# A change to a kernel

A Trainium2 kernel in Tile for eight cores. Each change is traced through the code before it is run; then its result is given, and at the end why.

## The inputs

From the reference program:

~~~python
kernel_name = 'mk_prb_d2_jaxref_r8_97765e'
~~~

The reference program's inputs, by name, type and shape, before any split over the cores:

~~~text
L0_attn_x: bfloat16 [4, 1024, 128]
L0_attn_wq: bfloat16 [128, 128]
L0_attn_aq: bfloat16 [16, 128]
L0_attn_bq: bfloat16 [128, 16]
L0_attn_wk: bfloat16 [128, 128]
L0_attn_ak: bfloat16 [16, 128]
L0_attn_bk: bfloat16 [128, 16]
L0_attn_wv: bfloat16 [128, 128]
L0_attn_av: bfloat16 [16, 128]
L0_attn_bv: bfloat16 [128, 16]
L0_attn_wo: bfloat16 [128, 128]
L0_attn_ao: bfloat16 [16, 128]
L0_attn_bo: bfloat16 [128, 16]
L0_ffn_Wr: bfloat16 [128, 8]
L0_ffn_W1: bfloat16 [8, 128, 512]
L0_ffn_W2: bfloat16 [8, 512, 128]
L0_ffn_W3: bfloat16 [8, 128, 512]
L1_attn_W: bfloat16 [768, 128]
L1_attn_b: bfloat16 [768]
L1_attn_Wd: bfloat16 [128, 256]
L1_ffn_gate_w: bfloat16 [128, 8]
L1_ffn_gate_b: bfloat16 [8]
L1_ffn_w1: bfloat16 [8, 128, 512]
L1_ffn_b1: bfloat16 [8, 512]
L1_ffn_w2: bfloat16 [8, 512, 128]
L1_ffn_b2: bfloat16 [8, 128]
~~~

## The kernel

This version passes the check below. Parts that the changes do not touch are left out, as marked.

~~~python
import concourse.bass as bass
from concourse import mybir
from concourse.masks import make_identity
AF = mybir.ActivationFunctionType
ALU = mybir.AluOpType
BF = mybir.dt.bfloat16
F32 = mybir.dt.float32
U32 = mybir.dt.uint32
AX = mybir.AxisListType
ET = mybir.EngineType
GROUPS = [
    [(0, 0, 512)],
    [(1, 0, 448), (7, 448, 64)],
    [(2, 0, 384), (6, 384, 128)],
    [(3, 0, 320), (5, 320, 192)],
    [(4, 0, 256)],
]
def input_shard_spec():
    return {"L0_attn_x": (("core_a", "core_b"), None, None)}
def kernel(tc, ins, outs):
    nc = tc.nc
    V, S, G, T = nc.vector, nc.scalar, nc.gpsimd, nc.tensor
    with tc.sbuf_pool(name="cst", bufs=1) as cst, tc.sbuf_pool(name="wk", bufs=2) as wk:
        _body(tc, nc, V, S, G, T, cst, wk, ins, outs)
def _body(tc, nc, V, S, G, T, cst, wk, ins, outs):
    ins = {k: v[tuple(slice(None) for _ in v.shape)] for k, v in ins.items()}
    def sb(name, shape, dt=F32):
        return cst.tile(list(shape), dt, name=name)
# ... lines 29 to 42 left out
    def ld_w(i):
        n = "kqvo"[i]
        ld(out=w4[:, i, :], in_=ins["L0_attn_w" + n])
        ld(out=b4[:, i, :], in_=ins["L0_attn_b" + n])
        ld(out=a4[:, i, :], in_=ins["L0_attn_a" + n])
    def ld_w13(e, n):
        ld(out=W1[:, e:e + n], in_=ins["L0_ffn_W1"][e:e + n].rearrange("e d f -> d e f"))
        ld(out=W3[:, e:e + n], in_=ins["L0_ffn_W3"][e:e + n].rearrange("e d f -> d e f"))
# ... lines 51 to 75 left out
    id_f = sb("id_f", [128, 128])
    make_identity(nc, id_f[:])
    id_b = sb("id_b", [128, 128], BF)
# ... lines 79 to 81 left out
    G.affine_select(out=msk2[:], in_=msk2[:], pattern=[[64, 2], [1, 64]], compare_op=ALU.is_ge, fill=0.0, base=0, channel_multiplier=-1)
    iota8 = sb("iota8", [128, 8])
    G.iota(iota8[:], pattern=[[1, 8]], base=0, channel_multiplier=0, allow_small_or_imprecise_dtypes=True)
    ones_f = sb("ones_f", [128, 1])
    G.memset(ones_f[:], 1.0)
    perm = sb("perm", [128, 2, 128], BF)
    kmask = sb("kmask", [128, 4])
    msk = sb("msk", [128, 1, 64], BF)
    C = sb("C", [128, 2, 17])
    def ln_rs(mv, rs):
        V.tensor_scalar(out=rs, in0=mv, scalar1=1e-5, scalar2=None, op0=ALU.add)
        S.activation(rs, rs, AF.Ln)
        S.activation(rs, rs, AF.Exp, scale=-0.5)
    def ln_apply(eng, out, x, m, r):
        eng.tensor_scalar(out=out, in0=x, scalar1=m, scalar2=r, op0=ALU.subtract, op1=ALU.mult)
    def router(lg, x32, wr, name, bias=None, eps=False, use_tanh=False):
        l = sb(name + "l", [128, 4, 8])
        if bias is None:
# ... lines 100 to 107 left out
        V.tensor_tensor(out=ex[:], in0=mx[:], in1=mx[:, :, 0:1].broadcast_to([128, 4, 8]), op=ALU.subtract)
# ... lines 109 to 129 left out
        V.tensor_tensor(out=den[:], in0=ex[:, :, 0:1], in1=ex[:, :, 1:2], op=ALU.add)
# ... lines 131 to 136 left out
        V.tensor_tensor(out=w[:], in0=ex[:, :, 0:2], in1=den[:].broadcast_to([128, 4, 2]), op=ALU.mult)
        for k, t in ((0, cb), (1, cb2)):
            V.tensor_tensor(out=t[:], in0=t[:], in1=w[:, :, k:k + 1].broadcast_to([128, 4, 8]), op=ALU.mult)
        V.tensor_tensor(out=cb[:], in0=cb[:], in1=cb2[:], op=ALU.add)
        yield cb
    cbd = nc.dram_tensor("cbd", [8, 512], F32)
    with tc.manual_schedule(engines={ET.Activation, ET.PE, ET.DVE, ET.Pool, ET.SP}):
# ... lines 144 to 146 left out
        V.reduce_sum(out=kmask[:], in_=id_f[:].rearrange("p (i j d) -> p j i d", j=4, d=8), axis=AX.XY)
# ... lines 148 to 156 left out
        with tc.psum_pool(name="ps", bufs=1) as ps:
            def bank(name, shape=(128, 512), dt=F32):
                return ps.tile(list(shape), dt, name=name, tag="hg", bufs=3)
            def bank2(name, shape=(128, 2, 512), dt=F32):
                return ps.tile(list(shape), dt, name=name, tag="sc", bufs=2)
            def bankc(name, shape=(128, 512), dt=F32):
                return ps.tile(list(shape), dt, name=name, tag="cy")
            wmt = [bankc("wm")]
            def warm(n):
                for _ in range(n):
                    T.matmul(wmt[0][:, 0:128], lhsT=id_b[:], rhs=id_b[:], start=True, stop=True)
            bT = sb("bT", [16, 4, 128], BF)
            WT = sb("WT", [128, 4, 128], BF)
            fold_t = []
            def fold_a(lo, hi, ev):
                bt = bank("bt", (16, 4, 128), BF)
                fold_t.append(bt)
                for i in range(lo, hi):
                    T.transpose(bt[:, i, :], b4[:, i, :], id_b[:])
                ev(bT[:, lo:hi], bt[:, lo:hi])
            def fold_b(lo, hi, ev):
                wt = bank("wt", (128, 4, 128))
                for i in range(lo, hi):
                    T.matmul(wt[:, i, :], lhsT=w4[:, i, :], rhs=id_b[:], start=True, stop=False)
                    T.matmul(wt[:, i, :], lhsT=a4[:, i, :], rhs=bT[:, i, :], start=False, stop=True)
                ev(WT[:, lo:hi], wt[:, lo:hi])
            def s_16th(o, i):
                S.activation(o, i, AF.Copy, scale=1.0 / 16)
            def v_16th(o, i):
                V.tensor_scalar(out=o, in0=i, scalar1=1.0 / 16, scalar2=None, op0=ALU.mult)
            st = sb("st", [128, 8, 6])
            mva = sb("mva", [128, 8, 2])
            rsa = sb("rsa", [128, 8, 1])
            nmr = sb("nmr", [128, 8, 1])
            xna = sb("xna", [128, 8, 128], BF)
            xaT = sb("xaT", [128, 2, 512], BF)
            pta = [bank2("pta%d" % h, (128, 4, 128), BF) for h in range(2)]
            warm(16)
            fold_a(0, 2, lambda o, i: None)
            for h in range(2):
                lo, hi = 4 * h, 4 * h + 4
# ... lines 198 to 211 left out
            for c in range(2, 8):
                ln_apply(V, xna[:, c, :], x_all[:, c, :], mva[:, c, 0:1], rsa[:, c, :])
            for h in range(2):
                for c in range(4):
                    T.transpose(pta[h][:, c, :], xna[:, 4 * h + c, :], id_b[:])
                V.tensor_copy(xaT[:, h, :].rearrange("d (p c) -> d c p", c=4), pta[h][:])
                warm(3)
            xo16 = sb("xo16", [128, 512], BF)
            KT = sb("KT", [128, 1024], BF)
            KTm = sb("KTm", [128, 4, 1024], BF)
            def kview(t, h):
                return t.rearrange("d (m h r) -> d m h r", h=2, r=64)[:, :, h, :]
# ... lines 224 to 230 left out
            QT = sb("QT", [128, 512], BF)
# ... lines 232 to 235 left out
            V.tensor_copy(kview(KT[:], 1), pks[1])
            V.tensor_copy(xo16[:].unsqueeze(1), xaT[:, bass.ds(h_v, 1), :])
            xoc16 = sb("xoc16", [128, 4, 128], BF)
            xoc = xoc16[:].rearrange("d c p -> d (c p)")
            warm(6)
            steps = [(j, gi, i2) for j in range(4) for gi in range(5) for i2 in range(2)]
            NS = len(steps)
            sct, Pt, cur = {}, {}, {}
            def score(s):
                j, gi, i2 = steps[s]
                sc = bank2("scr")
                for kb, off, n in GROUPS[gi]:
                    for k in range(2):
                        i = 2 * i2 + k
                        T.matmul(sc[:, k, off:off + n], lhsT=KTm[32 * i:32 * i + 32, j, 128 * kb:128 * kb + 128], rhs=QT[32 * i:32 * i + 32, 512 - n:512], start=True, stop=True)
                sct[s] = sc
            def expo(s):
                j, gi, i2 = steps[s]
                if i2 == 0:
                    Pt[(j, gi)] = wk.tile([128, 4, 512], BF, name="P", tag="P", bufs=7)
                P = Pt[(j, gi)]
                wid = GROUPS[gi][-1][1] + GROUPS[gi][-1][2]
                S.activation(P[:, 2 * i2:2 * i2 + 2, 0:wid], sct.pop(s)[:, :, 0:wid], AF.Exp, bias=-25.0, scale=1.0 / 8.0 ** 0.5)
                if i2 == 1:
                    eng = V if s == NS - 1 else G
                    for kb, off, n in GROUPS[gi]:
                        eng.tensor_tensor(out=P[:, :, off:off + 64], in0=P[:, :, off:off + 64], in1=msk[:].broadcast_to([128, 4, 64]), op=ALU.mult)
            cds = []
            def pv_group(q):
                j, gi = divmod(q, 5)
                P = Pt.pop((j, gi))
                first, last = gi == 0 and j != 1, gi == 4 and j != 0
                if first:
                    cur["ctx"] = bankc("ctx")
                ctx = cur["ctx"]
                for kb, off, n in GROUPS[gi]:
                    for i in range(4):
                        T.matmul(ctx[32 * i:32 * i + 32, 512 - n:512], lhsT=vaug[:, kb, j, i, :], rhs=P[:, i, off:off + n], start=first, stop=last, skip_group_check=True)
                if last and j < 3:
                    cd = sb("cd%d" % (j // 2), [128, 512])
                    V.tensor_copy(cd[:], ctx[:])
                    cds.append(cd)
                elif last:
                    V.tensor_tensor(out=cds[1][:], in0=cds[1][:], in1=ctx[:], op=ALU.add)
            hts, acs, xcs, cBs = {}, {}, {}, {}
            def xc_load(e):
                cBs[e] = wk.tile([128, 512], F32, name="cB", tag="cB", bufs=4)
                nc.sync.dma_start(out=cBs[e][:], in_=cbd[e:e + 1, :].partition_broadcast(128).rearrange("p o l -> p (o l)"))
            def xc(e):
                xcs[e] = sb("xc%d" % e, [128, 512], BF)
                G.tensor_tensor(out=xcs[e][:], in0=xo32[:].rearrange("d c p -> d (c p)"), in1=cBs.pop(e)[:], op=ALU.mult)
                if e + 4 < 8:
                    xc_load(e + 4)
            def ffn_ph(b):
                e, f = divmod(b, 4)
                ph = bank("ph")
                T.matmul(ph[:], lhsT=W1[:, e, f::4], rhs=xoc, start=True, stop=True)
                t = wk.tile([128, 512], F32, name="t", tag="f32", bufs=3)
                S.activation(t[:], ph[:], AF.Tanh, scale=0.5)
                u = wk.tile([128, 512], F32, name="u", tag="uu", bufs=6)
                V.scalar_tensor_tensor(out=u[:], in0=t[:], scalar=1.0, in1=ph[:], op0=ALU.add, op1=ALU.mult)
                hts[b] = u
            def ffn_pg(b):
                e, f = divmod(b, 4)
                pg = bank("pg")
                T.matmul(pg[:], lhsT=W3[:, e, f::4], rhs=xcs[e][:], start=True, stop=True)
                ac = wk.tile([128, 512], BF, name="ac", tag="ac", bufs=18)
                V.tensor_tensor(out=ac[:], in0=hts.pop(b)[:], in1=pg[:], op=ALU.mult)
                acs[b] = ac
            def ffn_y(b, y, first, last):
                e, f = divmod(b, 4)
                ac = acs.pop(b)
                for c in range(4):
                    T.matmul(y[:, c, :], lhsT=ac[:, 128 * c:128 * c + 128], rhs=W2[:, e, f, :], start=first and c == 0, stop=last and c == 3, skip_group_check=True)
# ... lines 310 to 317 left out
            Wo = sb("Wo", [128, 2, 128], BF)
            y_sb = sb("y_sb", [128, 4, 128])
            cns, st8 = [], {}
            def own():
                V.tensor_copy(x_own[:], x_all[:, bass.ds(4 * h_v, 4), :])
                V.tensor_copy(mvo[:], mva[:, bass.ds(4 * h_v, 4), 0:1])
                V.tensor_copy(rso[:], rsa[:, bass.ds(4 * h_v, 4), :])
                for c in range(4):
                    ln_apply(V, xn[:, c, :], x_own[:, c, :], mvo[:, c, :], rso[:, c, :])
                V.tensor_copy(wr[:], wr_b[:])
                V.tensor_copy(xoc16[:], xo16[:].rearrange("d (p c) -> d c p", c=4))
            def own_T():
                pt = bank("pt", (128, 4, 128))
                for c in range(4):
                    T.transpose(pt[:, c, :], xn[:, c, :], id_f[:])
                V.tensor_copy(xo32[:], pt[:])
            def values(n):
                pv = bank("pv", (128, 4, 128))
                for k in range(4):
                    kb = 4 * n + k
                    for h in range(2):
                        T.matmul(pv[64 * h:64 * h + 64, k, :], lhsT=xaT[:, h, 64 * kb:64 * kb + 64], rhs=WT[:, 2, :], start=True, stop=True)
                pvr = pv[:].rearrange("p k (i j d) -> p k i j d", j=4, d=8)
                for j in range(4):
                    o = 16 * (j % 2)
                    V.tensor_copy(vaug[:, 4 * n:4 * n + 4, j, :, o:o + 8], pvr[:, :, :, j, :])
            def ktm(j):
                V.tensor_scalar(out=KTm[:, j, :], in0=KT[:], scalar1=kmask[:, j:j + 1], scalar2=None, op0=ALU.mult)
            def logits0(lo, hi):
                if lo == 0:
                    st8["lg"] = bank("lgt", (128, 4, 8))
                for c in range(lo, hi):
                    T.matmul(st8["lg"][:, c, :], lhsT=xo32[:, c, :], rhs=wr[:, 0, :], start=True, stop=True)
                if hi == 4:
                    st8["r"] = router(st8["lg"], xo32, wr[:, 0, :], "r0")
                    next(st8["r"])
            def load_u():
                for e in range(0, 8, 4):
                    ld(out=U1[:, e:e + 4], in_=ins["L1_ffn_w1"][e:e + 4].rearrange("e d f -> d e f"))
                    ld(out=U2[:, e:e + 4], in_=ins["L1_ffn_w2"][e:e + 4].rearrange("e (p b) d -> p e b d", b=4))
            def router_act():
                next(st8["r"])
            def router_end():
                st8["cb"] = next(st8["r"])
            def combine_bcast():
                cbT_p = bank("cbT_p", (8, 4, 128))
                for c in range(4):
                    T.transpose(cbT_p[:, c, :], st8["cb"][:, c, :], id_f[:])
                cbT0 = sb("cbT0", [8, 4, 128])
                V.tensor_scalar(out=cbT0[:], in0=cbT_p[:], scalar1=0.5, scalar2=None, op0=ALU.mult)
                nc.sync.dma_start(out=cbd[:, :], in_=cbT0[:].rearrange("e c p -> e (c p)"))
                for e in range(4):
                    xc_load(e)
            def l1_wg():
                wgp = bank("wgp", (128, 6, 128), BF)
                for k in range(6):
                    T.transpose(wgp[:, k, :], wg[:, k, :], id_b[:])
                V.tensor_copy(WgT[:], wgp[:])
            def l1_wd():
                wdp = bank("wdp", (128, 2, 128), BF)
                for k in range(2):
                    T.transpose(wdp[:, k, :], wd[:, 128 * k:128 * k + 128], id_b[:])
                V.tensor_scalar(out=WdT[:], in0=wdp[:], scalar1=0.5, scalar2=None, op0=ALU.mult)
            def out_weights():
                wop = bank("wop", (128, 2, 128))
                for k in range(2):
                    T.matmul(wop[:, k, :], lhsT=perm[:, k, :], rhs=WT[:, 3, :], start=True, stop=True)
                V.tensor_copy(Wo[:], wop[:])
            def norm_a(k):
                dt_ = bank("dt_", (128, 4, 8))
                for c in range(4):
                    T.matmul(dt_[:, c, :], lhsT=cds[k][:, c::4], rhs=id_f[:, 8::16], start=True, stop=True)
                rd = wk.tile([128, 4, 8], F32, name="rd", tag="rd")
                V.reciprocal(rd[:], dt_[:])
                st8["rd%d" % k] = dt_
                rdx = wk.tile([128, 4, 8, 16], F32, name="rdx", tag="f32", bufs=3)
                V.tensor_copy(rdx[:], rd[:].unsqueeze(3).broadcast_to([128, 4, 8, 16]))
                st8["rdx%d" % k] = rdx
            good = sb("good", [128, 2, 32])
            gsum = sb("gsum", [128, 1])
            nok = sb("nok", [1, 1], mybir.dt.int32)
            def check_a(k):
                d = st8["rd%d" % k][:].rearrange("p c e -> p (c e)")
                V.tensor_scalar(out=good[:, k, :], in0=d, scalar1=1e30, scalar2=None, op0=ALU.is_le)
                V.scalar_tensor_tensor(out=good[:, k, :], in0=d, scalar=1e-25, in1=good[:, k, :], op0=ALU.is_ge, op1=ALU.mult)
            def check_b():
                V.reduce_sum(out=gsum[:], in_=good[:].rearrange("p k e -> p (k e)"), axis=AX.X)
                cnt = bankc("cnt", (1, 1))
                T.matmul(cnt[:], lhsT=gsum[:], rhs=ones_f[:], start=True, stop=True)
                V.tensor_copy(nok[:], cnt[:])
                st8["n_ok"] = nc.values_load(nok[:], min_val=0, max_val=8192)
            def norm_b(k):
                rb = bank("rb")
                for c in range(4):
                    T.matmul(rb[:, 128 * c:128 * c + 128], lhsT=st8["rdx%d" % k][:, c].rearrange("p a r -> p (a r)"), rhs=id_f[:], start=True, stop=True)
                cn = sb("cn%d" % len(cns), [128, 4, 128], BF)
                V.tensor_tensor(out=cn[:], in0=cds[k][:].rearrange("k (p c) -> k c p", c=4), in1=rb[:].rearrange("k (c p) -> k c p", c=4), op=ALU.mult)
                cns.append(cn)
            def out_proj(k, y, last):
                for c in range(4):
                    T.matmul(y[:, c, :], lhsT=cns[k][:, c, :], rhs=Wo[:, k, :], start=False, stop=last and c == 3, skip_group_check=True)
            def l1_consts():
                V.tensor_scalar(out=bgh[:], in0=bg_b[:], scalar1=0.5, scalar2=None, op0=ALU.mult)
                V.tensor_scalar(out=bgp[:], in0=bg_b[:], scalar1=0.5, scalar2=None, op0=ALU.add)
                V.tensor_copy(gbf[:], gb_b[:])
                V.tensor_copy(b1f[:], b1_b[:])
                V.memset(C[:], 1.0)
            bgh = sb("bgh", [128, 6])
            bgp = sb("bgp", [128, 6])
            gbf = sb("gbf", [128, 8])
            b1f = sb("b1f", [128, 8, 4])
            fill = {
                1: [lambda: values(0)],
                2: [own_T, lambda: values(1)],
                3: [lambda: logits0(0, 2)],
                4: [lambda: logits0(2, 4)],
                5: [lambda: ktm(1)],
                6: [router_act, router_end],
                8: [combine_bcast],
                9: [load_u, lambda: ktm(2)],
                16: [lambda: ktm(3)],
                17: [lambda: fold_a(3, 4, v_16th)],
                18: [lambda: fold_b(3, 4, V.tensor_copy)],
                19: [out_weights],
                21: [l1_wg],
                22: [l1_wd],
                23: [l1_consts],
                26: [lambda: norm_a(0)],
                27: [lambda: check_a(0)],
                29: [lambda: norm_b(0)],
            }
            def exact_attention():
                one = bass.ds
                def pt_(shape, name):
                    return wk.tile(list(shape), F32, name=name, tag="P", bufs=7)
                qt2 = sb("qt2", [128, 2, 4])
                G.iota(qt2[:], pattern=[[64, 2], [256, 4]], base=0, channel_multiplier=1, allow_small_or_imprecise_dtypes=True)
                G.tensor_scalar(out=qt2[64:128], in0=qt2[64:128], scalar1=64.0, scalar2=None, op0=ALU.add)
                qt = sb("qt", [128, 4])
                V.tensor_copy(qt[:].unsqueeze(1), qt2[:, one(h_v, 1), :])
# ... lines 458 to 461 left out
                qk = wk.tile([128, 512], F32, name="qk", tag="cB", bufs=4)
# ... lines 463 to 466 left out
                mxf = mx[:].rearrange("q c j i -> q (c j) i")
                ma = pt_([128, 1024], "ma")
                ss = pt_([128, 1024], "ss")
                Qc = wk.tile([128, 128], BF, name="Qc", tag="ac", bufs=18)
                Kc = wk.tile([128, 1024], BF, name="Kc", tag="uu", bufs=6)
                with tc.For_i(0, 16) as qj:
                    qc, j = qj // 4, qj % 4
                    V.tensor_copy(Qc[:], QT[:, one(qc * 128, 128)])
                    V.tensor_copy(Kc[:].unsqueeze(1), KTm[:, one(j, 1), :])
                    V.tensor_scalar(out=ma[:], in0=kt[:], scalar1=qt[:, one(qc, 1)], scalar2=-1e30, op0=ALU.is_gt, op1=ALU.mult)
# ... lines 477 to 487 left out
                zz = wk.tile([128, 128], BF, name="zz", tag="ac", bufs=18)
                V.memset(zz[:], 0.0)
                Z = wk.tile([128, 4, 128], BF, name="Z", tag="ac", bufs=18)
                q2 = wk.tile([128, 512], BF, name="q2", tag="ac", bufs=18)
                k2 = wk.tile([128, 1024], BF, name="k2", tag="uu", bufs=6)
                ecd = pt_([128, 2, 512], "ecd")
                V.memset(ecd[:], 0.0)
                kk = wk.tile([128, 128], BF, name="kk", tag="ac", bufs=18)
                vv = wk.tile([128, 4, 32], BF, name="vv", tag="ac", bufs=18)
                keep = sb("keep", [128, 4])
                V.tensor_scalar(out=keep[:], in0=kmask[:], scalar1=-1.0, scalar2=1.0, op0=ALU.mult, op1=ALU.add)
                P = wk.tile([128, 4, 512], BF, name="P", tag="P", bufs=7)
                se = wk.tile([128, 512], F32, name="se", tag="f32", bufs=3)
                mk = wk.tile([128, 1, 512], BF, name="mk", tag="ac", bufs=18)
                with tc.For_i(0, 4) as j:
# ... lines 503 to 513 left out
                    with tc.For_i(0, 8) as kb:
# ... lines 515 to 523 left out
                        for i in range(4):
                            T.matmul(ctx[32 * i:32 * i + 32, :], lhsT=vv[:, i, :], rhs=P[:, i, :], start=False, stop=False, skip_group_check=True)
                    V.tensor_tensor(out=ecd[:, one(j // 2, 1), :], in0=ecd[:, one(j // 2, 1), :], in1=ctx[:].unsqueeze(1), op=ALU.add)
                for k in range(2):
                    V.tensor_copy(cds[k][:], ecd[:, k, :])
                    norm_a(k)
                    norm_b(k)
                for k in range(2):
                    for c in range(4):
                        T.matmul(yl[:, c, :], lhsT=cns[2 + k][:, c, :], rhs=Wo[:, k, :], start=k == 0 and c == 0, stop=k == 1 and c == 3, skip_group_check=True)
                V.tensor_tensor(out=yl[:], in0=yl[:], in1=ysv[:], op=ALU.add)
            F0, P0 = 9, 14
            PV = {4 + 2 * q: [q] for q in range(10)}
            PV.update({28: [10], 29: [11], 30: [12], 31: [13], 32: [14], 37: [15, 16], 38: [17], 39: [18]})
            WIN = ((23, 27, 2), (33, 36, 2))
            nb, ng, ny, win = 0, 0, 0, None
            fold_a(2, 3, v_16th)
            score(0)
            fold_b(2, 3, V.tensor_copy)
            own()
            for s in range(NS):
                if s + 1 < NS:
                    score(s + 1)
                expo(s)
                for f in fill.get(s, []):
                    f()
                if s < 4:
                    warm(6)
                if 12 <= s < 20:
                    xc(s - 12)
                if s >= F0 and nb < 32:
                    ffn_ph(nb)
                    nb += 1
                for q in PV.get(s, []):
                    pv_group(q)
                for n, (lo, hi, k) in enumerate(WIN):
                    if s == lo:
                        win = bankc("yw", (128, 4, 128))
                        first_y = ny
                    if lo <= s <= hi:
                        for i in range(k):
                            if ny < ng:
                                ffn_y(ny, win, ny == first_y, False)
                                ny += 1
                    if s == hi:
                        V.tensor_tensor(out=y_sb[:], in0=y_sb[:] if n else x_own[:], in1=win[:], op=ALU.add)
                if s >= P0:
                    for _ in range(2 if s % 3 == 2 else 1):
                        if ng < nb:
                            ffn_pg(ng)
                            ng += 1
            yl = bank2("yl", (128, 4, 128))
            for c in range(4):
                T.matmul(yl[:, c, :], lhsT=id_f[:], rhs=y_sb[:, c, :], start=c == 0, stop=False, skip_group_check=True)
            def ffn_step(k):
                nonlocal nb, ng, ny
                if nb < 32:
                    ffn_ph(nb)
                    nb += 1
                for _ in range(k):
                    if ny < ng:
                        ffn_y(ny, yl, False, False)
                        ny += 1
                if ng < nb:
                    ffn_pg(ng)
                    ng += 1
            pv_group(19)
            ffn_step(3)
            norm_a(1)
            check_a(1)
            ffn_step(4)
            norm_b(1)
            check_b()
            S.preload_act_table_set("natural_log_exp_and_others")
            while ny < 32:
                ffn_step(4)
            ysv = sb("ysv", [128, 4, 128])
            S.copy(ysv[:], yl[:])
            out_proj(0, yl, False)
            out_proj(1, yl, True)
            with tc.If(st8["n_ok"] < 8192):
                exact_attention()
            x1 = sb("x1", [128, 4, 128])
            st1 = sb("st1", [128, 4, 6])
            mv1 = sb("mv1", [128, 4, 2])
            rs1 = sb("rs1", [128, 4, 1])
            xn1 = sb("xn1", [128, 4, 128])
            for c in range(4):
                V.bn_stats(out=st1[:, c, :], in_=yl[:, c, :])
            for c in range(4):
                V.bn_aggr(out=mv1[:, c, :], in_=st1[:, c, :])
            ln_rs(mv1[:, :, 1:2], rs1[:])
            nm1 = sb("nm1", [128, 4, 1])
            V.scalar_tensor_tensor(out=nm1[:, 2:4], in0=mv1[:, 2:4, 0:1], scalar=-1.0, in1=rs1[:, 2:4], op0=ALU.mult, op1=ALU.mult)
            pt1 = bank("pt1", (128, 4, 128))
            for c in (0, 2, 1, 3):
                if c < 2:
                    ln_apply(V, xn1[:, c, :], yl[:, c, :], mv1[:, c, 0:1], rs1[:, c, :])
                else:
                    S.activation(xn1[:, c, :], yl[:, c, :], AF.Identity, bias=nm1[:, c, :], scale=rs1[:, c, :])
            S.preload_act_table_set("gelu_and_others")
            wmt[0] = bankc("wm1")
            warm(24)
            for c in (0, 2, 1, 3):
                T.transpose(pt1[:, c, :], xn1[:, c, :], id_f[:])
                warm(2)
            xp16 = sb("xp16", [128, 4, 128], BF)
            xp32 = sb("xp32", [128, 4, 128])
            V.tensor_copy(xp16[:], pt1[:])
            V.tensor_copy(xp32[:], pt1[:])
            S.copy(x1[:], yl[:])
            warm(6)
            xpl = xp16[:].rearrange("d c p -> d p c")
            xpc = xp16[:].rearrange("d c p -> d (c p)")
            phs, accs, ys = {}, {}, {}
            def l1_ph(b):
                e, f = divmod(b, 4)
                ph = bank("ph")
                T.matmul(ph[:], lhsT=U1[:, e, f::4], rhs=xpc, start=True, stop=True)
                phs[b] = ph
            def l1_act(b):
                e, f = divmod(b, 4)
                ac = wk.tile([128, 512], BF, name="ac", tag="ac", bufs=18)
                S.activation(ac[:], phs.pop(b)[:], AF.Gelu, bias=b1f[:, e, f:f + 1])
                accs[b] = ac
            def l1_y(b):
                e, f = divmod(b, 4)
                if f == 0:
                    ys[e] = (bankc if e % 3 == 2 else bank2)("y", (128, 4, 128))
                y = ys[e]
                ac = accs.pop(b)
                for c in range(4):
                    T.matmul(y[:, c, :], lhsT=ac[:, 128 * c:128 * c + 128], rhs=U2[:, e, f, :], start=f == 0 and c == 0, stop=f == 3 and c == 3, skip_group_check=True)
                if f == 3 and e > 0:
                    l1_comb(e)
            def l1_comb(e):
                y = ys[e]
                for c in range(4):
                    V.scalar_tensor_tensor(out=(ob if e == 7 else x1)[:, c, :], in0=y[:, c, :], scalar=l1["cb"][:, c, e:e + 1], in1=x1[:, c, :], op0=ALU.mult, op1=ALU.add)
# ... lines 663 to 666 left out
            def gate_mm(n):
                g, k = gts[n]
                z = bank("z")
                T.matmul(z[:], lhsT=WgT[:, 2 * k + g, :], rhs=xpl, start=True, stop=True)
                zt[n] = z
            def gate_act(n):
                g, k = gts[n]
                t = wk.tile([128, 512], F32, name="t", tag="uu" if k == 1 else "f32", bufs=6 if k == 1 else 3)
                S.activation(t[:], zt[n][:], AF.Tanh, bias=bgh[:, 2 * k + g:2 * k + g + 1], scale=0.5)
                zt[n] = (zt[n], t)
                if k == 0:
                    G.tensor_scalar(out=Ft[:, g, :], in0=t[:], scalar1=0.5, scalar2=0.5, op0=ALU.mult, op1=ALU.add)
                if k == 2:
                    sg = wk.tile([128, 512], F32, name="sg", tag="uu", bufs=6)
                    G.tensor_scalar(out=sg[:], in0=t[:], scalar1=0.5, scalar2=0.5, op0=ALU.mult, op1=ALU.add)
                    V.scalar_tensor_tensor(out=sg[:], in0=zt[n][0][:], scalar=bgp[:, 4 + g:5 + g], in1=sg[:], op0=ALU.add, op1=ALU.max)
                    sgs[g] = sg
                if k == 1:
                    V.scalar_tensor_tensor(out=Ut[:, g, :], in0=t[:], scalar=1.0, in1=sgs[g][:], op0=ALU.add, op1=ALU.mult)
# ... lines 686 to 696 left out
            def logits1(lo, hi):
                if lo == 0:
                    l1["lg"] = bank2("lg1", (128, 4, 8))
                for c in range(lo, hi):
                    T.matmul(l1["lg"][:, c, :], lhsT=xp32[:, c, :], rhs=wr[:, 1, :], start=True, stop=True)
            def route_a():
                l1["r"] = router(l1["lg"], xp32, wr[:, 1, :], "r1", bias=gbf[:], eps=True, use_tanh=True)
                next(l1["r"])
            def route_b():
                next(l1["r"])
                l1["cb"] = next(l1["r"])
            def prods():
                G.tensor_copy(Fs[:], Ft[:, :, 0::64])
                pt_ = wk.tile([128, 2, 8, 32], F32, name="prd", tag="uu", bufs=6)
                G.tensor_tensor(out=pt_[:], in0=Fr[:, :, :, 0:32], in1=Fr[:, :, :, 32:64], op=ALU.mult)
                G.memset(Ft[:, :, 0::64], 0.0)
                w = 16
                while w:
                    o = pt_[:, :, :, 0:w] if w > 1 else ex[:, 1].unsqueeze(3)
                    G.tensor_tensor(out=o, in0=pt_[:, :, :, 0:w], in1=pt_[:, :, :, w:2 * w], op=ALU.mult)
                    w //= 2
            def scan(out, g):
                V.tensor_tensor_scan(out=out[:, g, :], data0=Ft[:, g, :], data1=Ut[:, g, :], initial=0.0, op0=ALU.mult, op1=ALU.add)
            def local(g):
                scan(hl, g)
                if g == 1:
                    V.tensor_copy(ex[:, 0], hl[:, :, 63::64])
# ... lines 724 to 730 left out
            def comb_T():
                cp = sb("cp", [128, 4, 16], BF)
                V.tensor_copy(cp[:, :, 0:8], l1["cb"][:])
                V.tensor_tensor(out=cp[:, :, 8:16], in0=l1["cb"][:], in1=cp[:, :, 0:8], op=ALU.subtract)
                l1["cp"] = cp
            def comb_T2():
                cp = l1["cp"]
                cbp = bankc("cbp", (16, 4, 128), BF)
                for c in range(4):
                    T.transpose(cbp[:, c, :], cp[:, c, :], id_b[:])
                V.tensor_copy(cbT[:], cbp[:])
# ... lines 742 to 797 left out
            ov = outs[0].rearrange("b (m h q c) d -> b h m q (c d)", h=2, q=16, c=4)
            for r in range(8):
                [nc.sync, nc.scalar, nc.gpsimd][(0, 2, 1, 0, 1, 2, 0, 1)[r]].dma_start(out=ov[r // 2, r % 2], in_=og[:, r, :])
~~~

## The check

Each version is built for the chip and then run in the instruction-level simulator with its race detector on. The run must end, and the outputs must be finite and agree with the reference within bounds. A version can fail by a data race, a semaphore race, a deadlock, NaN or inf, wrong values, a read of memory that it has not written, or a refusal by the build. The simulator fills memory that was never written with NaN and refuses most reads of bytes that still belong to an earlier tile. Tile gives a tile its slot at its first write; tiles of one tag take their slots in the order in which the code first writes them, while other ready work may be reordered; a deadlock over slots is found when the kernel is built.

## Change 1, to the kernel above

~~~diff
--- before.py
+++ after.py
@@ -85,6 +85,8 @@
     ones_f = sb("ones_f", [128, 1])
     G.memset(ones_f[:], 1.0)
     perm = sb("perm", [128, 2, 128], BF)
+    shf = sb("shf", [128, 128])
+    G.tensor_copy(shf[:].rearrange("p (a b r) -> p a b r", b=2, r=8), id_f[:].rearrange("p (a b r) -> p a b r", b=2, r=8)[:, :, 1:2, :].broadcast_to([128, 8, 2, 8]))
     kmask = sb("kmask", [128, 4])
     msk = sb("msk", [128, 1, 64], BF)
     C = sb("C", [128, 2, 17])
@@ -157,8 +159,10 @@
         with tc.psum_pool(name="ps", bufs=1) as ps:
             def bank(name, shape=(128, 512), dt=F32):
                 return ps.tile(list(shape), dt, name=name, tag="hg", bufs=3)
-            def bank2(name, shape=(128, 2, 512), dt=F32):
-                return ps.tile(list(shape), dt, name=name, tag="sc", bufs=2)
+            p4 = tc.psum_pool(name="p4", bufs=1)
+            p4t = p4.__enter__()
+            def bank2(name, shape=(128, 512), dt=F32):
+                return p1t.tile(list(shape), dt, name=name, tag="y", bufs=4)
             def bankc(name, shape=(128, 512), dt=F32):
                 return ps.tile(list(shape), dt, name=name, tag="cy")
             wmt = [bankc("wm")]
@@ -190,7 +194,6 @@
             nmr = sb("nmr", [128, 8, 1])
             xna = sb("xna", [128, 8, 128], BF)
             xaT = sb("xaT", [128, 2, 512], BF)
-            pta = [bank2("pta%d" % h, (128, 4, 128), BF) for h in range(2)]
             warm(16)
             fold_a(0, 2, lambda o, i: None)
             for h in range(2):
@@ -212,9 +215,10 @@
             for c in range(2, 8):
                 ln_apply(V, xna[:, c, :], x_all[:, c, :], mva[:, c, 0:1], rsa[:, c, :])
             for h in range(2):
-                for c in range(4):
-                    T.transpose(pta[h][:, c, :], xna[:, 4 * h + c, :], id_b[:])
-                V.tensor_copy(xaT[:, h, :].rearrange("d (p c) -> d c p", c=4), pta[h][:])
+                pta = bank("pta", (128, 4, 128), BF)
+                for c in range(4):
+                    T.transpose(pta[:, c, :], xna[:, 4 * h + c, :], id_b[:])
+                V.tensor_copy(xaT[:, h, :].rearrange("d (p c) -> d c p", c=4), pta[:])
                 warm(3)
             xo16 = sb("xo16", [128, 512], BF)
             KT = sb("KT", [128, 1024], BF)
@@ -238,28 +242,24 @@
             xoc16 = sb("xoc16", [128, 4, 128], BF)
             xoc = xoc16[:].rearrange("d c p -> d (c p)")
             warm(6)
-            steps = [(j, gi, i2) for j in range(4) for gi in range(5) for i2 in range(2)]
+            steps = [(j, gi) for j in range(4) for gi in range(5)]
             NS = len(steps)
             sct, Pt, cur = {}, {}, {}
             def score(s):
-                j, gi, i2 = steps[s]
-                sc = bank2("scr")
+                j, gi = steps[s]
+                sc = p4t.tile([128, 4, 512], F32, name="scr", tag="sc")
                 for kb, off, n in GROUPS[gi]:
-                    for k in range(2):
-                        i = 2 * i2 + k
-                        T.matmul(sc[:, k, off:off + n], lhsT=KTm[32 * i:32 * i + 32, j, 128 * kb:128 * kb + 128], rhs=QT[32 * i:32 * i + 32, 512 - n:512], start=True, stop=True)
+                    for i in range(4):
+                        T.matmul(sc[:, i, off:off + n], lhsT=KTm[32 * i:32 * i + 32, j, 128 * kb:128 * kb + 128], rhs=QT[32 * i:32 * i + 32, 512 - n:512], start=True, stop=True)
                 sct[s] = sc
             def expo(s):
-                j, gi, i2 = steps[s]
-                if i2 == 0:
-                    Pt[(j, gi)] = wk.tile([128, 4, 512], BF, name="P", tag="P", bufs=7)
-                P = Pt[(j, gi)]
+                j, gi = steps[s]
+                P = Pt[(j, gi)] = wk.tile([128, 4, 512], BF, name="P", tag="P", bufs=6)
                 wid = GROUPS[gi][-1][1] + GROUPS[gi][-1][2]
-                S.activation(P[:, 2 * i2:2 * i2 + 2, 0:wid], sct.pop(s)[:, :, 0:wid], AF.Exp, bias=-25.0, scale=1.0 / 8.0 ** 0.5)
-                if i2 == 1:
-                    eng = V if s == NS - 1 else G
-                    for kb, off, n in GROUPS[gi]:
-                        eng.tensor_tensor(out=P[:, :, off:off + 64], in0=P[:, :, off:off + 64], in1=msk[:].broadcast_to([128, 4, 64]), op=ALU.mult)
+                S.activation(P[:, :, 0:wid], sct.pop(s)[:, :, 0:wid], AF.Exp, bias=-25.0, scale=1.0 / 8.0 ** 0.5)
+                eng = V if s == NS - 1 else G
+                for kb, off, n in GROUPS[gi]:
+                    eng.tensor_tensor(out=P[:, :, off:off + 64], in0=P[:, :, off:off + 64], in1=msk[:].broadcast_to([128, 4, 64]), op=ALU.mult)
             cds = []
             def pv_group(q):
                 j, gi = divmod(q, 5)
@@ -290,9 +290,14 @@
                 e, f = divmod(b, 4)
                 ph = bank("ph")
                 T.matmul(ph[:], lhsT=W1[:, e, f::4], rhs=xoc, start=True, stop=True)
+                hts[b] = ph
+            def ffn_t(b):
                 t = wk.tile([128, 512], F32, name="t", tag="f32", bufs=3)
-                S.activation(t[:], ph[:], AF.Tanh, scale=0.5)
-                u = wk.tile([128, 512], F32, name="u", tag="uu", bufs=6)
+                S.activation(t[:], hts[b][:], AF.Tanh, scale=0.5)
+                hts[b] = (t, hts[b])
+            def ffn_u(b):
+                t, ph = hts[b]
+                u = wk.tile([128, 512], F32, name="u", tag="uu", bufs=8)
                 V.scalar_tensor_tensor(out=u[:], in0=t[:], scalar=1.0, in1=ph[:], op0=ALU.add, op1=ALU.mult)
                 hts[b] = u
             def ffn_pg(b):
@@ -383,21 +388,20 @@
                 for k in range(2):
                     T.matmul(wop[:, k, :], lhsT=perm[:, k, :], rhs=WT[:, 3, :], start=True, stop=True)
                 V.tensor_copy(Wo[:], wop[:])
-            def norm_a(k):
-                dt_ = bank("dt_", (128, 4, 8))
-                for c in range(4):
-                    T.matmul(dt_[:, c, :], lhsT=cds[k][:, c::4], rhs=id_f[:, 8::16], start=True, stop=True)
-                rd = wk.tile([128, 4, 8], F32, name="rd", tag="rd")
-                V.reciprocal(rd[:], dt_[:])
-                st8["rd%d" % k] = dt_
-                rdx = wk.tile([128, 4, 8, 16], F32, name="rdx", tag="f32", bufs=3)
-                V.tensor_copy(rdx[:], rd[:].unsqueeze(3).broadcast_to([128, 4, 8, 16]))
-                st8["rdx%d" % k] = rdx
+            def norm(k):
+                db = bank("db")
+                T.matmul(db[:], lhsT=shf[:], rhs=cds[k][:], start=True, stop=True)
+                cn = sb("cn%d" % len(cns), [128, 4, 128], BF)
+                V.tensor_tensor(out=cn[:], in0=cds[k][:].rearrange("k (p c) -> k c p", c=4), in1=db[:].rearrange("k (p c) -> k c p", c=4), op=ALU.divide)
+                cns.append(cn)
             good = sb("good", [128, 2, 32])
             gsum = sb("gsum", [128, 1])
             nok = sb("nok", [1, 1], mybir.dt.int32)
             def check_a(k):
-                d = st8["rd%d" % k][:].rearrange("p c e -> p (c e)")
+                dt_ = bank("dt_", (128, 4, 8))
+                for c in range(4):
+                    T.matmul(dt_[:, c, :], lhsT=cds[k][:, c::4], rhs=id_f[:, 8::16], start=True, stop=True)
+                d = dt_[:].rearrange("p c e -> p (c e)")
                 V.tensor_scalar(out=good[:, k, :], in0=d, scalar1=1e30, scalar2=None, op0=ALU.is_le)
                 V.scalar_tensor_tensor(out=good[:, k, :], in0=d, scalar=1e-25, in1=good[:, k, :], op0=ALU.is_ge, op1=ALU.mult)
             def check_b():
@@ -406,16 +410,9 @@
                 T.matmul(cnt[:], lhsT=gsum[:], rhs=ones_f[:], start=True, stop=True)
                 V.tensor_copy(nok[:], cnt[:])
                 st8["n_ok"] = nc.values_load(nok[:], min_val=0, max_val=8192)
-            def norm_b(k):
-                rb = bank("rb")
-                for c in range(4):
-                    T.matmul(rb[:, 128 * c:128 * c + 128], lhsT=st8["rdx%d" % k][:, c].rearrange("p a r -> p (a r)"), rhs=id_f[:], start=True, stop=True)
-                cn = sb("cn%d" % len(cns), [128, 4, 128], BF)
-                V.tensor_tensor(out=cn[:], in0=cds[k][:].rearrange("k (p c) -> k c p", c=4), in1=rb[:].rearrange("k (c p) -> k c p", c=4), op=ALU.mult)
-                cns.append(cn)
             def out_proj(k, y, last):
                 for c in range(4):
-                    T.matmul(y[:, c, :], lhsT=cns[k][:, c, :], rhs=Wo[:, k, :], start=False, stop=last and c == 3, skip_group_check=True)
+                    T.matmul(y[:, c, :], lhsT=cns[k][:, c, :], rhs=Wo[:, k, :], start=k == 0 and c == 0, stop=last and c == 3, skip_group_check=True)
             def l1_consts():
                 V.tensor_scalar(out=bgh[:], in0=bg_b[:], scalar1=0.5, scalar2=None, op0=ALU.mult)
                 V.tensor_scalar(out=bgp[:], in0=bg_b[:], scalar1=0.5, scalar2=None, op0=ALU.add)
@@ -427,29 +424,23 @@
             gbf = sb("gbf", [128, 8])
             b1f = sb("b1f", [128, 8, 4])
             fill = {
-                1: [lambda: values(0)],
-                2: [own_T, lambda: values(1)],
-                3: [lambda: logits0(0, 2)],
-                4: [lambda: logits0(2, 4)],
-                5: [lambda: ktm(1)],
-                6: [router_act, router_end],
-                8: [combine_bcast],
-                9: [load_u, lambda: ktm(2)],
-                16: [lambda: ktm(3)],
-                17: [lambda: fold_a(3, 4, v_16th)],
-                18: [lambda: fold_b(3, 4, V.tensor_copy)],
-                19: [out_weights],
-                21: [l1_wg],
-                22: [l1_wd],
-                23: [l1_consts],
-                26: [lambda: norm_a(0)],
-                27: [lambda: check_a(0)],
-                29: [lambda: norm_b(0)],
+                0: [lambda: values(0), own_T],
+                1: [lambda: values(1), lambda: logits0(0, 4)],
+                2: [lambda: ktm(1), router_act, router_end],
+                3: [combine_bcast, load_u],
+                5: [lambda: ktm(2)],
+                7: [lambda: fold_a(3, 4, v_16th)],
+                8: [lambda: fold_b(3, 4, V.tensor_copy)],
+                9: [out_weights, lambda: ktm(3)],
+                10: [l1_wg],
+                11: [l1_wd],
+                12: [l1_consts, lambda: norm(0)],
+                13: [lambda: check_a(0)],
             }
             def exact_attention():
                 one = bass.ds
                 def pt_(shape, name):
-                    return wk.tile(list(shape), F32, name=name, tag="P", bufs=7)
+                    return wk.tile(list(shape), F32, name=name, tag="P", bufs=6)
                 qt2 = sb("qt2", [128, 2, 4])
                 G.iota(qt2[:], pattern=[[64, 2], [256, 4]], base=0, channel_multiplier=1, allow_small_or_imprecise_dtypes=True)
                 G.tensor_scalar(out=qt2[64:128], in0=qt2[64:128], scalar1=64.0, scalar2=None, op0=ALU.add)
@@ -468,7 +459,7 @@
                 ma = pt_([128, 1024], "ma")
                 ss = pt_([128, 1024], "ss")
                 Qc = wk.tile([128, 128], BF, name="Qc", tag="ac", bufs=18)
-                Kc = wk.tile([128, 1024], BF, name="Kc", tag="uu", bufs=6)
+                Kc = wk.tile([128, 1024], BF, name="Kc", tag="uu", bufs=8)
                 with tc.For_i(0, 16) as qj:
                     qc, j = qj // 4, qj % 4
                     V.tensor_copy(Qc[:], QT[:, one(qc * 128, 128)])
@@ -489,14 +480,14 @@
                 V.memset(zz[:], 0.0)
                 Z = wk.tile([128, 4, 128], BF, name="Z", tag="ac", bufs=18)
                 q2 = wk.tile([128, 512], BF, name="q2", tag="ac", bufs=18)
-                k2 = wk.tile([128, 1024], BF, name="k2", tag="uu", bufs=6)
+                k2 = wk.tile([128, 1024], BF, name="k2", tag="uu", bufs=8)
                 ecd = pt_([128, 2, 512], "ecd")
                 V.memset(ecd[:], 0.0)
                 kk = wk.tile([128, 128], BF, name="kk", tag="ac", bufs=18)
                 vv = wk.tile([128, 4, 32], BF, name="vv", tag="ac", bufs=18)
                 keep = sb("keep", [128, 4])
                 V.tensor_scalar(out=keep[:], in0=kmask[:], scalar1=-1.0, scalar2=1.0, op0=ALU.mult, op1=ALU.add)
-                P = wk.tile([128, 4, 512], BF, name="P", tag="P", bufs=7)
+                P = wk.tile([128, 4, 512], BF, name="P", tag="P", bufs=6)
                 se = wk.tile([128, 512], F32, name="se", tag="f32", bufs=3)
                 mk = wk.tile([128, 1, 512], BF, name="mk", tag="ac", bufs=18)
                 with tc.For_i(0, 4) as j:
@@ -526,36 +517,42 @@
                     V.tensor_tensor(out=ecd[:, one(j // 2, 1), :], in0=ecd[:, one(j // 2, 1), :], in1=ctx[:].unsqueeze(1), op=ALU.add)
                 for k in range(2):
                     V.tensor_copy(cds[k][:], ecd[:, k, :])
-                    norm_a(k)
-                    norm_b(k)
+                    norm(k)
                 for k in range(2):
                     for c in range(4):
-                        T.matmul(yl[:, c, :], lhsT=cns[2 + k][:, c, :], rhs=Wo[:, k, :], start=k == 0 and c == 0, stop=k == 1 and c == 3, skip_group_check=True)
-                V.tensor_tensor(out=yl[:], in0=yl[:], in1=ysv[:], op=ALU.add)
-            F0, P0 = 9, 14
-            PV = {4 + 2 * q: [q] for q in range(10)}
-            PV.update({28: [10], 29: [11], 30: [12], 31: [13], 32: [14], 37: [15, 16], 38: [17], 39: [18]})
-            WIN = ((23, 27, 2), (33, 36, 2))
+                        T.matmul(yo[:, c, :], lhsT=cns[2 + k][:, c, :], rhs=Wo[:, k, :], start=k == 0 and c == 0, stop=k == 1 and c == 3, skip_group_check=True)
+            TN = {s: 2 for s in range(3, 19)}
+            PG = {s: 3 if s % 2 else 2 for s in range(6, 20)}
+            PV = {2: [0, 1], 13: [10, 11], 14: [12, 13], 15: [14], 18: [15, 16, 17], 19: [18]}
+            PV.update({q + 1: [q] for q in range(2, 10)})
+            WIN = ((11, 12, 6), (16, 17, 6))
+            XC = {s: s - 5 for s in range(5, 13)}
             nb, ng, ny, win = 0, 0, 0, None
+            def pg(n):
+                nonlocal ng
+                for _ in range(n):
+                    if ng < nu:
+                        ffn_pg(ng)
+                        ng += 1
             fold_a(2, 3, v_16th)
             score(0)
             fold_b(2, 3, V.tensor_copy)
             own()
+            nu = 0
             for s in range(NS):
-                if s + 1 < NS:
-                    score(s + 1)
                 expo(s)
+                tn, gn = TN.get(s, 0), PG.get(s, 0)
+                pg(1 if gn else 0)
+                if tn:
+                    ffn_ph(nb)
+                for q in PV.get(s, []):
+                    pv_group(q)
+                if tn > 1:
+                    ffn_ph(nb + 1)
+                if s in XC:
+                    xc(XC[s])
                 for f in fill.get(s, []):
                     f()
-                if s < 4:
-                    warm(6)
-                if 12 <= s < 20:
-                    xc(s - 12)
-                if s >= F0 and nb < 32:
-                    ffn_ph(nb)
-                    nb += 1
-                for q in PV.get(s, []):
-                    pv_group(q)
                 for n, (lo, hi, k) in enumerate(WIN):
                     if s == lo:
                         win = bankc("yw", (128, 4, 128))
@@ -567,49 +564,54 @@
                                 ny += 1
                     if s == hi:
                         V.tensor_tensor(out=y_sb[:], in0=y_sb[:] if n else x_own[:], in1=win[:], op=ALU.add)
-                if s >= P0:
-                    for _ in range(2 if s % 3 == 2 else 1):
-                        if ng < nb:
-                            ffn_pg(ng)
-                            ng += 1
+                pg(gn - 1)
+                if s < 3:
+                    warm(8)
+                for i in range(tn):
+                    ffn_t(nb + i)
+                if s + 1 < NS:
+                    score(s + 1)
+                for i in range(tn):
+                    ffn_u(nb + i)
+                nb += tn
+                nu = nb
+            p4.__exit__(None, None, None)
+            p1 = tc.psum_pool(name="p1", bufs=1)
+            p1t = p1.__enter__()
             yl = bank2("yl", (128, 4, 128))
-            for c in range(4):
-                T.matmul(yl[:, c, :], lhsT=id_f[:], rhs=y_sb[:, c, :], start=c == 0, stop=False, skip_group_check=True)
-            def ffn_step(k):
-                nonlocal nb, ng, ny
-                if nb < 32:
-                    ffn_ph(nb)
-                    nb += 1
+            yo = bank2("yo", (128, 4, 128))
+            first_y = ny
+            def ys_(k):
+                nonlocal ny
                 for _ in range(k):
                     if ny < ng:
-                        ffn_y(ny, yl, False, False)
+                        ffn_y(ny, yl, ny == first_y, False)
                         ny += 1
-                if ng < nb:
-                    ffn_pg(ng)
-                    ng += 1
             pv_group(19)
-            ffn_step(3)
-            norm_a(1)
+            ys_(4)
+            norm(1)
+            pg(4)
             check_a(1)
-            ffn_step(4)
-            norm_b(1)
+            ys_(4)
+            pg(4)
+            out_proj(0, yo, False)
+            out_proj(1, yo, True)
             check_b()
             S.preload_act_table_set("natural_log_exp_and_others")
-            while ny < 32:
-                ffn_step(4)
+            pg(32)
+            ys_(32)
             ysv = sb("ysv", [128, 4, 128])
-            S.copy(ysv[:], yl[:])
-            out_proj(0, yl, False)
-            out_proj(1, yl, True)
+            V.tensor_tensor(out=ysv[:], in0=yl[:], in1=y_sb[:], op=ALU.add)
             with tc.If(st8["n_ok"] < 8192):
                 exact_attention()
             x1 = sb("x1", [128, 4, 128])
+            V.tensor_tensor(out=x1[:], in0=yo[:], in1=ysv[:], op=ALU.add)
             st1 = sb("st1", [128, 4, 6])
             mv1 = sb("mv1", [128, 4, 2])
             rs1 = sb("rs1", [128, 4, 1])
             xn1 = sb("xn1", [128, 4, 128])
             for c in range(4):
-                V.bn_stats(out=st1[:, c, :], in_=yl[:, c, :])
+                V.bn_stats(out=st1[:, c, :], in_=x1[:, c, :])
             for c in range(4):
                 V.bn_aggr(out=mv1[:, c, :], in_=st1[:, c, :])
             ln_rs(mv1[:, :, 1:2], rs1[:])
@@ -618,9 +620,9 @@
             pt1 = bank("pt1", (128, 4, 128))
             for c in (0, 2, 1, 3):
                 if c < 2:
-                    ln_apply(V, xn1[:, c, :], yl[:, c, :], mv1[:, c, 0:1], rs1[:, c, :])
+                    ln_apply(V, xn1[:, c, :], x1[:, c, :], mv1[:, c, 0:1], rs1[:, c, :])
                 else:
-                    S.activation(xn1[:, c, :], yl[:, c, :], AF.Identity, bias=nm1[:, c, :], scale=rs1[:, c, :])
+                    S.activation(xn1[:, c, :], x1[:, c, :], AF.Identity, bias=nm1[:, c, :], scale=rs1[:, c, :])
             S.preload_act_table_set("gelu_and_others")
             wmt[0] = bankc("wm1")
             warm(24)
@@ -631,7 +633,6 @@
             xp32 = sb("xp32", [128, 4, 128])
             V.tensor_copy(xp16[:], pt1[:])
             V.tensor_copy(xp32[:], pt1[:])
-            S.copy(x1[:], yl[:])
             warm(6)
             xpl = xp16[:].rearrange("d c p -> d p c")
             xpc = xp16[:].rearrange("d c p -> d (c p)")
@@ -649,7 +650,7 @@
             def l1_y(b):
                 e, f = divmod(b, 4)
                 if f == 0:
-                    ys[e] = (bankc if e % 3 == 2 else bank2)("y", (128, 4, 128))
+                    ys[e] = bank2("y", (128, 4, 128))
                 y = ys[e]
                 ac = accs.pop(b)
                 for c in range(4):
@@ -671,13 +672,13 @@
                 zt[n] = z
             def gate_act(n):
                 g, k = gts[n]
-                t = wk.tile([128, 512], F32, name="t", tag="uu" if k == 1 else "f32", bufs=6 if k == 1 else 3)
+                t = wk.tile([128, 512], F32, name="t", tag="uu" if k == 1 else "f32", bufs=8 if k == 1 else 3)
                 S.activation(t[:], zt[n][:], AF.Tanh, bias=bgh[:, 2 * k + g:2 * k + g + 1], scale=0.5)
                 zt[n] = (zt[n], t)
                 if k == 0:
                     G.tensor_scalar(out=Ft[:, g, :], in0=t[:], scalar1=0.5, scalar2=0.5, op0=ALU.mult, op1=ALU.add)
                 if k == 2:
-                    sg = wk.tile([128, 512], F32, name="sg", tag="uu", bufs=6)
+                    sg = wk.tile([128, 512], F32, name="sg", tag="uu", bufs=8)
                     G.tensor_scalar(out=sg[:], in0=t[:], scalar1=0.5, scalar2=0.5, op0=ALU.mult, op1=ALU.add)
                     V.scalar_tensor_tensor(out=sg[:], in0=zt[n][0][:], scalar=bgp[:, 4 + g:5 + g], in1=sg[:], op0=ALU.add, op1=ALU.max)
                     sgs[g] = sg
@@ -707,7 +708,7 @@
                 l1["cb"] = next(l1["r"])
             def prods():
                 G.tensor_copy(Fs[:], Ft[:, :, 0::64])
-                pt_ = wk.tile([128, 2, 8, 32], F32, name="prd", tag="uu", bufs=6)
+                pt_ = wk.tile([128, 2, 8, 32], F32, name="prd", tag="uu", bufs=8)
                 G.tensor_tensor(out=pt_[:], in0=Fr[:, :, :, 0:32], in1=Fr[:, :, :, 32:64], op=ALU.mult)
                 G.memset(Ft[:, :, 0::64], 0.0)
                 w = 16
@@ -798,3 +799,4 @@
             ov = outs[0].rearrange("b (m h q c) d -> b h m q (c d)", h=2, q=16, c=4)
             for r in range(8):
                 [nc.sync, nc.scalar, nc.gpsimd][(0, 2, 1, 0, 1, 2, 0, 1)[r]].dma_start(out=ov[r // 2, r % 2], in_=og[:, r, :])
+            p1.__exit__(None, None, None)
~~~

### Trace

1. Hunks in order.
- `shf` added: [128,128] fp32 in SBUF, written by Pool from `id_f`.
- `bank2` moves to pool `p1t`, tag "y", 4 slots of one bank. A new pool `p4` is opened.
- `pta` moves to tag "hg", one per h.
- Steps merge to 20 (j, gi). `score` fills a [128,4,512] tile, tag "sc", one slot. `expo` handles four heads at once, and tag P has 6 slots.
- `ffn_ph` is split into `ffn_ph`, `ffn_t` and `ffn_u`. Tag uu has 8 slots.
- `norm_a`/`norm_b` become `norm`, a matmul with `shf` and a divide. `check_a` makes its own `dt_`. `out_proj` gets start at k=0, c=0.
- The fill, TN, PG, PV, WIN and XC tables and the loop order are new.
- `p4` closes and `p1` opens, with `yl` and `yo`. The tail computes `ysv` and `x1` on VectorE. L1's y tiles all come from `bank2`.

2. PSUM space. "hg" takes 3 banks and "cy" 1, in `ps`. `p4` takes 4*512*4 = 8192 bytes, 4 banks: 8 of 8. After `p4.__exit__`, `p1` takes 4. Entry and exit nest inside `ps`: p4 in, p4 out, p1 in, p1 out. `yl`'s banks are those of the last `scr`, whose last reader is `expo(19)`, a tracked access. SBUF: P loses 4096 bytes, uu gains 4096, `shf` adds 512 and `rd` goes; growth is a few hundred bytes at most.

3. Is `bank2` called before `p1t` exists? In the printed lines its first call is `yl = bank2(...)`, after `p1t = p1.__enter__()`. Lines 198-211, 224-230 and parts of exact_attention are left out, so a call there cannot be judged.

4. The score slot. In trip 0, `score(0)` ran before the loop, `expo(0)` reads it, and `score(1)` comes at the end of the step. `score(1)` waits on `expo(0)` (ScalarE), which waits only on `score(0)`. Trip 10 has the same shape. In trip 19, `if s + 1 < NS` stops it. Each `sc[:, i, ...]` is written from row tile i only, so no two row tiles share a bank, the case the Trainium skill's PSUM page warns of. The read is 4*512 = 2048 fp32, under ScalarE's 4K PSUM limit.

5. Do three "hg" slots deadlock? Step 7: `pg(1)` takes a slot, then the two ph tiles take the other two and stay until `ffn_u`. The next request (`bt` in the fill, then two pg tiles) needs the first slot, released by VectorE's `ac` multiply. That multiply is traced before all of these and waits on nothing later. Each following tile is evicted before the next needs its slot. Step 13: `dt_` is read by two VectorE ops, then pg tiles follow. Step 12: `db` is evicted by the divide. `ffn_u` releases both ph after `ffn_t`, and ScalarE reaches `ffn_t` directly after `expo(s)`. Steps 0 to 2 hold no ph, so `lgt` may live from step 1 to 2 beside `pv`. No cycle, with slots taken from the free pool.

6. Counts for uu and ac. TN gives 2 for s = 3..18: 32 ph. After step 5, 6 u tiles live; step 6 consumes 2 and adds 2, leaving 6; step 7 leaves 5. It stays within 8. `pg` totals after each step: 6:2, 7:5, 8:7, 9:10, 10:12, 11:15, 12:17, 13:20, 14:22, 15:24. Step 15 starts with nu = 24, so ng stops at 24; step 16 gives 26, step 17 gives 28, step 18 gives 30, step 19 gives 32. `ffn_y` takes 12 in steps 11-12 and 12 in 16-17. Live ac peaks at 13 of 18; 8 remain for `yl`. `ng < nu` prevents reading a ph or tuple in `hts` as a u.

7. xc. `XC` runs xc(0) at step 5 to xc(7) at 12. pg 4 (e=1) is traced in step 7, after xc(1) in step 6. pg 8 falls in step 9, after xc(2) in step 7. pg 28 falls in step 18. `xc_load` starts at step 3's `combine_bcast`, after `router_end` in step 2; each later load takes the slot that `xc(e)` has just read.

8. The single "cy" bank. ctx for j=0,1 lives from q0 (step 2) to q9 (step 10). yw holds it in steps 11-12. ctx j=2 runs 13-15, yw 16-17, and ctx j=3 from 18 to `pv_group(19)`; then `cnt`. Intervals never overlap, so no tile waits on a later one. `cds[0]` exists at step 10, before `norm(0)` at 12.

9. pv 0 and 1 at step 2 need vaug at kb 0, 1 and 7: values(0) and (1) are in steps 0 and 1. KTm j=1 is first read by score(5) in step 4, with ktm(1) in step 2. j=2 is read in step 9, ktm(2) in 5. j=3 is read in 14, ktm(3) in 9. WT[:,3] is written at step 8 and read at 9. q15 to q18 use P tiles expoed at or before step 18 and 19's start, except q18, whose expo is step 18, one step earlier. At most four P tiles live in the loop, of 6. exact_attention's own count under tag P is partly left out.

10. The new normalisation. `shf[p, 16a+8b+r] = id_f[p, 16a+8+r]`, so `db` row 16a+8b+r is row 16a+8+r of `cds[k]`. The removed path used row 16a+8 only (`id_f[:, 8::16]`). Are rows 16a+9..15 also denominators? `values` writes only `o:o+8` of vaug; the columns `o+8:o+16` are filled in left-out lines. If they were zero, 0/0 would give NaN. Printed lines neither prove nor disprove this; it stays an open risk. The index with r kept fits eight equal columns of ones. Layout: `db` keeps the column order of `cds`, and both operands use "k (p c) -> k c p", so elements match. The divide has one PSUM input, legal on VectorE; it writes SBUF.

11. Accumulation. `yo`: start at k=0,c=0 clears the bank's bits; c=1..3 then overwrite and k=1 adds. `yl`: `ny == first_y` with first_y = 24 and c==0, likewise. ysv = yl + y_sb carries all 32 contributions plus x_own; x1 = yo + ysv. Each add has one PSUM input. exact_attention rewrites `yo` before `x1` reads it, with start at its first matmul.

12. Tail. `xn1` and bn_stats read `x1`, written just before. L1's y tiles, `lg1`, `yl` and `yo` share four slots; `yl` and `yo` die at `ysv` and `x1`. The previous arrangement had three slots for the same use, two in "sc" and one in "cy", so this one is looser. `cbp` keeps "cy", as does `wm1`.

13. Weighing. Slots, order and accumulation close on printed lines. The riskiest new access is the divide by `db`, rows 16a+9..15 of `cds`; the index arithmetic closes its shape, while the fill of vaug is not visible. Left-out users of `bank2` or tag P are the second risk. The forecast is a pass; if wrong, NaN from the divide or a build fault over slots is likeliest.

Verdict before the run: it passes the check (chance of passing: 73 in 100).

### Result

The version deadlocked.

~~~text
concourse.bass_interp.DeadlockException: Deadlock detected!
Tile ctx_459 (needed by I-460, InstMatmult from kernel.py::273) is waiting for a slot of tag 'cy' of pool 'ps' (bufs=1); all of that tag's slots are held by wm_194.
If the tiles on a line above must be live at the same time, raise bufs= for their tag or give some of them another tag.
Core 0, ins I-461, InstMatmult from kernel.py::273 deadlocked waiting for instruction I-460, InstMatmult from kernel.py::273 to start in instruction I-461
Core 0, ins I-462, InstMatmult from kernel.py::273 deadlocked waiting for instruction I-461, InstMatmult from kernel.py::273 to start in instruction I-462
Core 0, ins I-464, InstMatmult from kernel.py::273 deadlocked waiting for instruction I-463, InstMatmult from kernels/tile_own_f
~~~

## Trying a fix

The message says that `ctx_459` waits for the only slot of tag 'cy' (bufs=1), held by `wm_194`, the tile of `wmt = [bankc("wm")]`. `PV[2]` is [0, 1], so step 2 calls `pv_group(0)`, which takes `bankc("ctx")`. Later in that same step `if s < 3: warm(8)` still writes `wmt[0]`. The slot of `wm` is free only after those eight matmuls, yet they stand behind the `ctx` matmuls in TensorE's order: a cycle. Before the change `warm(6)` ended at step 3 and `ctx` began at step 4. A repair can end every use of `wm` before step 2's `pv_group(0)`. Bounding the warm-up by 2 does so without another bank, and all 8 PSUM banks are taken. The message's last line is cut. No other printed `warm` call falls between `ctx` and `wm1`.

~~~diff
--- before.py
+++ after.py
@@ -566,5 +566,5 @@
                         V.tensor_tensor(out=y_sb[:], in0=y_sb[:] if n else x_own[:], in1=win[:], op=ALU.add)
                 pg(gn - 1)
-                if s < 3:
+                if s < 2:
                     warm(8)
                 for i in range(tn):
~~~

The last write to `wm` now comes in step 1, ahead of `ctx` in step 2, so the 'cy' slot can pass on. After it, up to the `tc.If`, come `yw`, `ctx`, `yw`, `ctx` and `cnt`, each finished before the next. No tile or byte is added. The deadlock may have hidden a second fault: zero denominators in rows 16a+9 to 16a+15 of `cds`, which rest on left-out lines, or slots in exact_attention. A pass is likelier. Chance of passing: 82 in 100.

The patched version stopped with an error in the simulator.

~~~text
concourse.bass_interp.WorkerFailure: Worker process crashed during simulation: 1 (exit code 1), 2 (exit code 1), 3 (exit code 1), 4 (exit code 1), 5 (exit code 1), 6 (exit code 1), 7 (exit code 1), 8 (exit code 1)
Worker 1 raised NotImplementedError: DVE TensorTensor wait:S[PE_88]>=331 out=[dt.bfloat16@cn0_923_set:[[512, 128], [1, 512]]] in=[dt.float32@cd0_799_set:[[512, 128], [1, 4], [4, 128]], dt.float32@db_921_set:[[512, 128], [1, 4], [4, 128]]] op=AluOpType.divide  update:S[DVE_88]++1 layer=timed_kernel: divide has no VectorE implementation on trn2 (neuron-cc rejects it); use GpSimd
(The other workers' errors are in this exception's `raised`, and on stderr.)
~~~

### A second try, on top of the first

The first fault is gone: the kernel now builds and the simulator runs as far as `cn0_923_set`, where another fault that the deadlock had hidden shows. Worker 1 reports that divide has no VectorE implementation on trn2. The instruction is the `V.tensor_tensor` in `norm(k)` with `op=ALU.divide`, which reads `cd0_799_set` and `db_921_set`; the change put it in place of the removed `V.reciprocal` and multiply. Moving it to GpSimd alone is no cure, since `db` lies in PSUM, which GpSimd cannot read. The repair can form the quotient from supported VectorE operations: `V.reciprocal` of `db` into an SBUF tile, then a multiply with `cds[k]`. The matmul with `shf` stays, and no other printed line divides. The other workers' errors are not shown.

~~~diff
--- before.py
+++ after.py
@@ -393,5 +393,7 @@
                 T.matmul(db[:], lhsT=shf[:], rhs=cds[k][:], start=True, stop=True)
                 cn = sb("cn%d" % len(cns), [128, 4, 128], BF)
-                V.tensor_tensor(out=cn[:], in0=cds[k][:].rearrange("k (p c) -> k c p", c=4), in1=db[:].rearrange("k (p c) -> k c p", c=4), op=ALU.divide)
+                rdb = wk.tile([128, 512], F32, name="rdb", tag="f32", bufs=3)
+                V.reciprocal(rdb[:], db[:])
+                V.tensor_tensor(out=cn[:], in0=cds[k][:].rearrange("k (p c) -> k c p", c=4), in1=rdb[:].rearrange("k (p c) -> k c p", c=4), op=ALU.mult)
                 cns.append(cn)
             good = sb("good", [128, 2, 32])
~~~

Both operations served the version before the change, reciprocal from PSUM included. `rdb` adds no space: it takes one of three 'f32' slots, as `rdx` did. In step 12 the earlier `t` tiles end at step 11's `ffn_u`, and `rdb` ends before step 12's two `t` tiles need more than the other slots. The remaining risk is rows 16a+9 to 16a+15 of `cds`: were they zero, the product would be NaN. Slots in exact_attention rest on left-out lines too. Chance of passing: 82 in 100.

The patched version passed the check.

The pass confirms that both faults are gone and that rows 16a+9 to 16a+15 gave no NaN; the patched version was not run on a chip. The patch cures both faults for the check. It gives up `warm(8)` in step 2 and the single divide. Starting `ctx` after `warm(8)` would break the same cycle and keep those eight matmuls, though no run tried it.

## Why change 1 failed

The first rule comes from the code: tag "cy" has one slot, since `bankc` sets no `bufs` and the pool has `bufs=1`, and a tile gives the slot back only after all its accesses. Where `tc.manual_schedule` fixes an engine's order, as it does here for TensorE, an access traced behind the next tenant's first write on the same engine can therefore never release it. In the original kernel `warm` ran under `if s < 4` and the first PV entry stood at step 4, which kept the two tenants apart.

The second rule comes from the second run's message: VectorE has no divide on trn2. The original kernel divided by `V.reciprocal` and a multiply, and so never met it.

On a chip. The build stops while the instructions are being ordered, so no program exists and nothing reaches a chip.

The trace in hindsight. Step 8 is wrong: "Intervals never overlap, so no tile waits on a later one." Its list of "cy" tenants omits wm, the tile that takes the slot first. Step 12 names `wm1` but not wm. Step 1 passes over the new `if s < 3: warm(8)` under "loop order", and step 9 reads PV only for data, not for the start of ctx.

Step 8 already put ctx's start at step 2. Setting the guard's last trip, s = 2, beside it, with `warm(8)` printed below the PV loop, would have shown wm alive after ctx's first write. Step 13's claim that slots close on printed lines falls with it.

Step 10 is wrong too: "The divide has one PSUM input, legal on VectorE" counts the inputs but does not ask whether the engine has the operation. The deadlock hid this fault until the second run. The open risk of that step, zero rows, did not come about: the patched version takes the reciprocal of the same rows and passed.

To carry over. When a change moves the first use of a tile in a one-slot tag to an earlier trip, list every tenant of that tag, warm-up tiles included, and compare each one's last access with the next one's first write, in code order within the trip too. When it brings in an operation that the kernel did not use on that engine before, check that the engine has it, apart from where its operands lie.
